# A change to a kernel

A Trainium2 kernel in raw Bass. Each change is traced through the code before it is run; then its result is given, and at the end why.

## The inputs

From the reference program:

~~~python
kernel_name = 'mk_xattn_ffn_d4_seqx_r8_3b9916'
~~~

The reference program's inputs, by name, type and shape:

~~~text
x: float32 [8, 128, 128]
ctx_1024: float32 [8, 128, 128]
mask_Bx1xSxS2_ik1: int32 [8, 1, 128, 128]
L0_xattn_w_q: float32 [128, 128]
L0_xattn_b_q: float32 [128]
L0_xattn_w_k: float32 [128, 128]
L0_xattn_b_k: float32 [128]
L0_xattn_w_v: float32 [128, 128]
L0_xattn_b_v: float32 [128]
L0_xattn_w_o: float32 [128, 128]
L0_xattn_b_o: float32 [128]
L0_ffn_sg: float32 [352, 128]
L0_ffn_su: float32 [352, 128]
L0_ffn_sd: float32 [128, 352]
L0_ffn_rg: float32 [7, 352, 128]
L0_ffn_ru: float32 [7, 352, 128]
L0_ffn_rd: float32 [7, 128, 352]
L0_ffn_wr: float32 [7, 128]
L0_ffn_rb: float32 [7]
L1_xattn_Wv: float32 [8, 8]
L1_xattn_Wk: float32 [8, 8]
L1_xattn_Wq: float32 [8, 8]
L1_xattn_Wo: float32 [128, 128]
L1_xattn_bo: float32 [128]
L1_ffn_Wr: float32 [128, 8]
L1_ffn_Wg: float32 [8, 128, 512]
L1_ffn_Wu: float32 [8, 128, 512]
L1_ffn_Wd: float32 [8, 512, 128]
L2_xattn_Wq: float32 [128, 128]
L2_xattn_Wk: float32 [128, 128]
L2_xattn_Wv: float32 [128, 128]
L2_xattn_bv: float32 [128]
L2_xattn_Wo: float32 [128, 128]
L2_xattn_bo: float32 [128]
L2_ffn_gate_w: float32 [128, 8]
L2_ffn_gate_b: float32 [8]
L2_ffn_w1: float32 [8, 128, 512]
L2_ffn_b1: float32 [8, 512]
L2_ffn_w2: float32 [8, 512, 128]
L2_ffn_b2: float32 [8, 128]
L3_xattn_qkv_w: float32 [384, 128]
L3_xattn_qkv_b: float32 [384]
L3_xattn_sa_out_w: float32 [128, 128]
L3_xattn_sa_out_b: float32 [128]
L3_xattn_in_proj_w: float32 [384, 128]
L3_xattn_in_proj_b: float32 [384]
L3_xattn_mha_out_w: float32 [128, 128]
L3_xattn_mha_out_b: float32 [128]
L3_xattn_lin1_w: float32 [512, 128]
L3_xattn_lin1_b: float32 [512]
L3_xattn_lin2_w: float32 [128, 512]
L3_xattn_lin2_b: float32 [128]
L3_xattn_ln1_g: float32 [128]
L3_xattn_ln1_b: float32 [128]
L3_xattn_ln2_g: float32 [128]
L3_xattn_ln2_b: float32 [128]
L3_xattn_ln3_g: float32 [128]
L3_xattn_ln3_b: float32 [128]
L3_ffn_router_w: float32 [8, 128]
L3_ffn_w1: float32 [8, 128, 256]
L3_ffn_w2: float32 [8, 256, 128]
~~~

## The kernel

This version passes the check below. Parts that the changes do not touch are left out, as marked.

~~~python
import concourse.bass as bass
from concourse import mybir
from contextlib import ExitStack
import numpy as np
F32 = mybir.dt.float32
F32R = mybir.dt.float32r
BF16 = mybir.dt.bfloat16
I32 = mybir.dt.int32
U32 = mybir.dt.uint32
ALU = mybir.AluOpType
ACT = mybir.ActivationFunctionType
AX = mybir.AxisListType
B, S, D = 8, 128, 128
LAYERS = 4
HEAD_DIM = [8, 8, 8, 16]
# ... lines 16 to 19 left out
EXPERTS = 8
DENSE = "dense"
CHUNKS = {0: 3, 1: 4, 2: 4, DENSE: 4, 3: 2}
GATED = {0: True, 1: True, 2: False, DENSE: False, 3: False}
# ... lines 24 to 29 left out
QC, KC, VC, OC, RC = 0, 512, 1024, 1152, 1280
# ... lines 31 to 34 left out
WEIGHT_PARTS = 4
IDENT, MASKS, LAM, IOTA, PICK, TILE, CONST_COLS = 0, 128, 384, 389, 397, 405, 413
LAM_Q, LAM_K, LAM_Q3, LAM_K3, LAM_ROW = range(5)
def expert_cols(kind):
# ... lines 39 to 137 stand in the diff
    ordinal, per_kind = {}, {}
    for step in steps:
        ordinal[step] = per_kind.get(step[0], 0)
        per_kind[step[0]] = ordinal[step] + 1
    TRANSPOSES = ("xT", "fT", "oT", "tT", "vT", "yT")
    SMALL = TRANSPOSES + ("query", "key", "value", "maxT", "mix", "out", "self_qkv", "self_out",
                          "route", "shareT", "weigh", "merge", "down")
    UNITS = ("scores0", "scores1", "expscores0", "expscores1")
# ... lines 146 to 153 stand in the diff
            bank_number = 2 + turn[0] % 2
            turn[0] += 1
        elif feeding:
# ... lines 157 to 163 left out
    READ = {"query": "query_split", "key": "key_split", "value": "value_copy", "maxT": "max_merge",
# ... lines 165 to 168 left out
    def read_count(step):
        kind = step[0]
        if kind in ("scores0", "scores1", "expscores0", "expscores1"):
            same = [u for u in units if u[0][:-1] == kind[:-1]]
            return same.index(step) + 1
        return ordinal[step] + 1
    dscratch = nc.dram_tensor("head_major_scratch", (16, B, S, 8), F32, kind="Internal").ap()
    with ExitStack() as stack:
        def sb(name, shape, dtype):
            return stack.enter_context(nc.sbuf_tensor(name, [shape[0], int(np.prod(shape[1:]))], dtype))[:, :]
        arena = {}
        def shared(name, shape, dtype, phase):
            at = arena.setdefault(phase, arena["base"])
            arena[phase] = at + 4 * shape[1]
            assert arena[phase] <= arena["base"] + ARENA_BYTES
            return nc.alloc_sbuf_tensor_at(name, shape, dtype, offset=at)[:, :]
        def split3(ap, a):
            return ap.rearrange("p (a c) -> p a c", a=a)
        sems = {}
# ... lines 188 to 208 left out
        bias = sb("bias_rows", [128, BIAS_COLS], F32R)
        raw = [sb(f"raw{i}", [128, RAW_COLS], F32) for i in range(2)]
        exp_w = [(sb(f"expert_hi{i}", [128, 1536], F32R), sb(f"expert_lo{i}", [128, 1536], F32R))
                 for i in range(2)]
        const = sb("const", [128, CONST_COLS], F32)
# ... lines 214 to 220 stand in the diff
        norms = split3(sb("norms", [128, 6 * D], F32), 6)
        mask1 = split3(sb("mask1", [128, B * S], BF16), B)
# ... lines 223 to 226 left out
        norm_x = [sb(f"norm_x{i}", [128, D], F32) for i in range(2)]
        norm_f = [sb(f"norm_f{i}", [128, D], F32) for i in range(2)]
        turned = {t: [(sb(f"{t}_hi{i}", [128, 128], F32R), sb(f"{t}_lo{i}", [128, 128], F32R))
# ... lines 230 to 251 stand in the diff
        expert_sum = sb("expert_sum", [128, B * 128], F32)
# ... lines 253 to 258 stand in the diff
        final_sum = split3(sb("final_sum_x", [128, 4 * D], F32), 4)
        final_norm = sb("final_norm_x", [128, D], F32)
        self_qkv = [sb(f"self_qkv_x{i}", [128, 384], F32) for i in range(2)]
        self_prod = sb("self_prod", [128, D], F32)
        self_s = [sb(f"self_s{i}", [128, 8], F32) for i in range(2)]
        self_v = [sb(f"self_v{i}", [128, D], F32) for i in range(2)]
        logits = split3(sb("logits_x", [128, B * EXPERTS], F32), B)
        top = split3(sb("top", [128, B * 8], F32), B)
        top_at = split3(sb("top_at", [128, B * 8], U32), B)
# ... lines 268 to 283 left out
        def small_of(step):
            return small[small_bank[step]]
# ... lines 286 to 295 left out
        summed = [s for s in steps if s[0] == "add_expert" and s[1] != DENSE and s[2] > 0]
        def sum_count(step):
            return summed.index(step) + 1
# ... lines 299 to 301 left out
        def source(t, l, b):
            k = ordinal[(t, l, b)]
            if t == "xT":
                if l < 3:
                    return norm_x[k % 2], "pre_norm", ordinal[("pre_norm", l, b)] + 1
                return x1[:, b, :], "mid_norm", b + 1
            if t == "tT":
                return tgt[:, b, :], "pre_norm", ordinal[("pre_norm", l, b)] + 1
            if t == "vT":
# ... lines 311 to 317 stand in the diff
            return norm_f[k % 2], "post_norm", k + 1
        def target(t, l, b):
            if t in ("fT", "yT"):
                return tuple(a[:, S * b:S * b + S] for a in ffn_in)
# ... lines 322 to 333 left out
        def part_of(item, part):
            cols = columns(item)
            edge = [(cols * i // WEIGHT_PARTS + 7) // 8 * 8 for i in range(WEIGHT_PARTS)] + [cols]
            return edge[part], edge[part + 1]
        def parts(item):
# ... lines 339 to 344 stand in the diff
            def load_item(i):
                kind, which = items[i]
                cols = columns(items[i])
                if i >= 2:
                    sp.wait_ge(sems["weights_split"], WEIGHT_PARTS * (i - 1))
# ... lines 350 to 354 left out
                sp.dma_start(raw[i % 2][:, 0:cols], src).then_inc(sems[f"raw{i % 2}"], 16)
# ... lines 356 to 358 left out
            sp.dma_start(probs[1][:, 0:B * S], ctx_in).then_inc(sems["loads_ctx"], 16)
            load_item(1)
            for step in steps:
# ... lines 362 to 364 left out
                if what == "shuffle_store":
                    _, l, b = step
                    sp.wait_ge(sems["mix_norm"], b + 1)
# ... lines 368 to 381 stand in the diff
                    sp.dma_start(x_out[:, 512 * n:512 * n + 512],
                                 x[:, 4 * n:4 * n + 4, :].rearrange("p b d -> p (b d)")).then_inc(sems["stored"], 16)
            sp.wait_ge(sems["stored"], 32)
        @block.gpsimd
        def _(pool):
            own = [0]
            def chain(instruction):
                own[0] += 1
                instruction.then_inc(sems["pool_own"], 1)
                pool.wait_ge(sems["pool_own"], own[0])
# ... lines 392 to 398 left out
            for step in steps:
                what = step[0]
                if what == "weights":
                    _, i, part = step
                    item = items[i]
                    hi, lo = parts(item)
                    a, z = part_of(item, part)
                    if part == 0:
                        pool.wait_ge(sems[f"raw{i % 2}"], 16 * (i // 2 + 1))
# ... lines 408 to 414 stand in the diff
                        sems["weights_split"], 1)
                    if i == 0 and part == WEIGHT_PARTS - 1:
# ... lines 417 to 419 left out
                if what == "add_expert" and step in summed:
                    _, kind, e, n = step
                    y = ordinal[step]
                    total = expert_sum[:, 512 * n:512 * n + 512]
# ... lines 424 to 430 stand in the diff
                    pool.wait_ge(sems["variance"], count)
                    if count == 1:
# ... lines 433 to 435 left out
        def _(act):
            act.wait_ge(sems["loads_ctx"], 16)
            act.activation(ctx[0], probs[1][:, 0:B * S], ACT.Copy).then_inc(sems["context_hi"], 1)
            act.wait_ge(sems["loads_bias"], 16)
            act.activation(bias, probs[0][:, 0:BIAS_COLS], ACT.Copy).then_inc(sems["const_rows"], 1)
            for step in steps:
                what = step[0]
                if what.endswith("_split") and what[:-6] in TRANSPOSES:
# ... lines 444 to 447 left out
                    if t == "xT" and (l, b) >= (0, 4):
                        act.wait_ge(sems["query"], 2 * (l * (B // 2) + b // 2 - 1))
                    if t in ("tT", "vT", "oT") and k >= 2:
                        user = {"tT": "self_qkv", "vT": "self_out", "oT": "out"}[t]
                        act.wait_ge(sems[user], k - 1)
                    act.activation(hi, small_of((t, l, b))[:, 0:128], ACT.Copy).then_inc(sems[f"{t}_hi"], 1)
                elif what in ("query_split", "key_split"):
# ... lines 455 to 463 stand in the diff
                    k = ordinal[step]
                    act.wait_ge(sems["value"], k + 1)
                    if k == 0:
                        act.wait_ge(sems["constants"], 1)
                    if k >= 2:
                        act.wait_ge(sems["mix"], k - 1)
                    d = HEAD_DIM[l]
                    to = split3((values3 if l == 3 else values)[par(l, b)], 128 // d)[:, :, 0:d]
                    act.activation(to, split3(small_of(("value", l, b))[:, 0:128], 128 // d),
                                   ACT.Copy).then_inc(sems["value_copy"], 1)
                elif what in ("exp0", "exp1"):
                    _, l, b = step
                    half = int(what[-1])
                    unit = (f"expscores{half}", l, b)
# ... lines 478 to 480 left out
                        act.wait_ge(sems["mix"], k - 1)
# ... lines 482 to 503 left out
                    act.wait_ge(sems["weigh"], k + 1)
                    if k >= 2:
                        act.wait_ge(sems["add_expert"], ordinal[("down", *weighs[k - 2][1:])] + 1)
                    act.activation(weight[k % 2], small_of(step), ACT.Copy).then_inc(sems["weigh_copy"], 1)
                elif what == "up":
# ... lines 509 to 515 left out
                    else:
                        if j >= 3:
                            act.wait_ge(sems["hidden_lo"], k - 2)
# ... lines 519 to 522 left out
                elif what == "hidden_split":
                    _, kind, e, n, c = step
                    k, j = chunk_ordinal(kind, e, n, c), local_chunk(kind, e, n, c)
                    if GATED[kind]:
                        y = ordinal[("down", kind, e, n)]
# ... lines 528 to 533 stand in the diff
        def _(dve):
            own = [0]
            def chain(instruction):
                own[0] += 1
                instruction.then_inc(sems["dve_own"], 1)
                dve.wait_ge(sems["dve_own"], own[0])
            norm_count = [0]
            pending = {}
            def statistics(key, src):
                i = norm_count[0] % 4
                norm_count[0] += 1
                pending[key] = i, norm_count[0]
                chain(dve.bn_stats(stats[i], src))
                chain(dve.bn_aggr(moments[i], stats[i]))
                dve.tensor_scalar(var_eps[i], moments[i][:, 1:2], EPS, None, ALU.add).then_inc(sems["variance"], 1)
            def normalize(key, out, src):
                i, count = pending.pop(key)
                dve.wait_ge(sems["rstd"], count)
                return dve.tensor_scalar(out, src, moments[i][:, 0:1], rstd[i], ALU.subtract, ALU.mult)
# ... lines 553 to 560 left out
                    dve.wait_ge(sems["merged"], ordinal[("merge", l - 1, n)] + 1)
            for i in range(2):
                dve.memset(max_parts[i].bitcast(F32), 0.0)
                dve.memset(values[i], 1.0)
                last = dve.memset(values3[i], 1.0)
# ... lines 566 to 578 left out
            for step in steps:
                what = step[0]
                if what.endswith("_split") and what[:-6] in TRANSPOSES:
# ... lines 582 to 585 left out
                    dve.tensor_tensor(lo, small_of((t, l, b))[:, 0:128], hi.bitcast(F32), ALU.subtract).then_inc(
                        sems[f"{t}_lo"], 1)
                elif what in ("query_split", "key_split"):
# ... lines 589 to 595 stand in the diff
                        if pair >= 2 and part == 0:
# ... lines 597 to 606 stand in the diff
                    _, l, b = step
                    x_ready(l, b)
                    statistics(step[1:], x[:, b, :])
                elif what == "pre_norm":
# ... lines 611 to 618 left out
                    normalize(step[1:], out, x[:, b, :]).then_inc(sems["pre_norm"], 1)
                elif what in ("max0", "max1"):
                    _, l, b = step
                    half = int(what[-1])
                    unit = (f"scores{half}", l, b)
# ... lines 624 to 626 left out
                elif what == "max_split":
# ... lines 628 to 631 left out
                        dve.wait_ge(sems["maxT"], k - 1)
                    heads = 128 // HEAD_DIM[l] // 4
                    m = split3(neg_max[k % 2][:, 0:4 * heads], heads)
                    to = max_parts[k % 2].rearrange("p (s j r) -> p j s r", s=4, j=heads)
# ... lines 636 to 640 left out
                        sems["max_split"], 1)
                elif what == "max_merge":
                    _, l, b = step
                    k = attn_ordinal(l, b)
                    dve.wait_ge(sems["maxT"], k + 1)
# ... lines 646 to 648 left out
                    dve.tensor_tensor(query_max[k % 2], queries(l, b).bitcast(F32),
                                      split3(small_of(("maxT", l, b)), 4), ALU.add).then_inc(sems["max_merge"], 1)
                elif what == "mix_norm":
                    _, l, b = step
                    k = attn_ordinal(l, b)
                    d = HEAD_DIM[l]
# ... lines 655 to 661 stand in the diff
                        dve.wait_ge(sems[f"shuffled{b % 2}"], 16 * (B // 2))
# ... lines 663 to 669 stand in the diff
                    k = ordinal[step]
                    dve.wait_ge(sems["out"], k + 1)
                    got = small_of(("out", l, b))[:, 0:128]
                    if l < 3:
                        dve.tensor_tensor(x[:, b, :], x[:, b, :], got, ALU.add).then_inc(sems["residual"], 1)
                    else:
                        dve.tensor_tensor(cross_sum[b % 2], x1[:, b, :], got, ALU.add).then_inc(sems["residual"], 1)
                elif what == "cross_stats":
                    _, l, b = step
                    dve.wait_ge(sems["residual"], ordinal[("residual", l, b)] + 1)
# ... lines 680 to 683 left out
                    affine(x2[:, b, :], 1).then_inc(sems["cross_norm"], 1)
# ... lines 685 to 702 left out
                elif what == "mid_stats":
                    _, l, b = step
                    dve.wait_ge(sems["self_out"], b + 1)
                    dve.tensor_tensor(mid_sum[b % 2], tgt[:, b, :], small_of(("self_out", l, b))[:, 0:128],
                                      ALU.add).then_inc(sems["self_residual"], 1)
                    dve.wait_ge(sems["self_residual"], b + 1)
                    statistics(("mid", b), mid_sum[b % 2])
                elif what == "mid_norm":
                    _, l, b = step
                    chain(normalize(("mid", b), x1[:, b, :], mid_sum[b % 2]))
                    affine(x1[:, b, :], 0).then_inc(sems["mid_norm"], 1)
                elif what == "final_stats":
                    _, l, b = step
                    dve.wait_ge(sems["merged"], ordinal[("merge", DENSE, b // 4)] + 1)
                    statistics(("final", b), final_sum[:, b % 4, :])
                elif what == "final_norm":
                    _, l, b = step
                    chain(normalize(("final", b), final_norm, final_sum[:, b % 4, :]))
                    chain(affine(final_norm, 2))
                    dve.tensor_tensor(x[:, b, :], x[:, b, :], final_norm, ALU.add).then_inc(sems["final_sum"], 1)
                elif what == "post_stats":
                    _, l, b = step
                    if l < 3:
                        dve.wait_ge(sems["residual"], ordinal[("residual", l, b)] + 1)
                    else:
                        dve.wait_ge(sems["final_sum"], b + 1)
# ... lines 729 to 735 left out
                elif what == "route":
                    l = step[1]
                    k = ordinal[step]
                    dve.wait_ge(sems["route"], k + 1)
                    dve.tensor_copy(logits, split3(small_of(step)[:, 0:64], B)).then_inc(sems["logits"], 1)
                    dve.wait_ge(sems["logits"], k + 1)
                    for b in range(B):
                        last = dve.max(top[:, b, :], logits[:, b, :])
                    chain(last)
                    for b in range(B):
                        last = dve.max_index(top_at[:, b, :], top[:, b, :], logits[:, b, :])
# ... lines 747 to 774 left out
                        dve.wait_ge(sems["shareT"], k)
# ... lines 776 to 780 left out
                    dve.wait_ge(sems["shareT"], k + 1)
# ... lines 782 to 792 left out
                            dve.wait_ge(sems["hidden_lo"], k - 2)
                        dve.tensor_tensor(hid[j % 3], gate[j % 3], bank((2 * j + 1) % 4), ALU.mult).then_inc(
                            sems["hidden"], 1)
                elif what == "hidden_split":
# ... lines 797 to 799 left out
                    hi = hid_hi[y % 2][:, 512 * c:512 * c + 512]
                    if GATED[kind]:
                        dve.wait_ge(sems["hidden_hi"], k + 1)
                    else:
# ... lines 804 to 809 stand in the diff
                        dve.wait_ge(sems["down"], y - 1)
                    dve.tensor_tensor(hid_lo[y % 2][:, 512 * c:512 * c + 512], hid[j % 3], hi.bitcast(F32),
                                      ALU.subtract).then_inc(sems["hidden_lo"], 1)
                elif what == "add_expert":
                    _, kind, e, n = step
                    y = ordinal[step]
                    dve.wait_ge(sems["down"], y + 1)
                    got = small_of(("down", *step[1:]))
                    total = expert_sum[:, 512 * n:512 * n + 512]
                    if e == 0 and (kind != 0):
                        order = (0, 1, 2, DENSE, 3)
                        dve.wait_ge(sems["merge"], ordinal[("merge", order[order.index(kind) - 1], n)] + 1)
                    if kind == DENSE:
                        dve.tensor_scalar(total, got, out_bias[:, 8:9], None, ALU.add).then_inc(
                            sems["add_expert"], 1)
                        continue
                    k = ordinal[("weigh", *step[1:])]
                    dve.wait_ge(sems["weigh_copy"], k + 1)
# ... lines 828 to 838 stand in the diff
                    else:
                        dve.tensor_tensor(to, weight[k % 2], got, ALU.mult).then_inc(sems["add_expert"], 1)
                elif what == "merge":
                    _, kind, n = step
                    dve.wait_ge(sems["merge"], ordinal[step] + 1)
                    got = split3(small_of(step), 4)
                    if kind == DENSE:
                        if n:
                            dve.wait_ge(sems["final_sum"], 4)
                        dve.tensor_tensor(final_sum, x2[:, 4 * n:4 * n + 4, :], got, ALU.add).then_inc(
                            sems["merged"], 1)
                    else:
                        tiles = x[:, 4 * n:4 * n + 4, :]
                        dve.tensor_tensor(tiles, tiles, got, ALU.add).then_inc(sems["merged"], 1)
        @block.tensor
        def _(pe):
# ... lines 855 to 864 left out
            def free_small(step):
                before = small_before[step]
                if before is not None:
                    pe.wait_ge(sems[READ[before[0]]], read_count(before))
            def free_unit(step):
                i = unit_at[step]
                if i >= 2:
                    before = units[i - 2]
                    pe.wait_ge(sems[READ[before[0]]], read_count(before))
            def bias_rows(l, a, z):
                return bias[32 * l:32 * l + 2, a:z]
# ... lines 876 to 889 left out
            for step in steps:
                what = step[0]
                if what in TRANSPOSES:
                    _, l, b = step
                    src, sem, value = source(*step)
# ... lines 895 to 897 left out
                elif what == "query":
                    _, l, pair, part = step
                    pe.wait_ge(sems["xT_lo"], ordinal[("xT", l, 2 * pair + 1)] + 1)
                    free_small(step)
                    to = split3(small_of(step), 2)
                    for i in range(2):
                        a = QC + 128 * (2 * part + i)
                        row = (bias_rows(l, a, a + 128), ones[32 * l:32 * l + 2, 0:256]) if l in (0, 3) else None
                        last = product(to[:, i, :], cut(att[l], a, a + 128), turned["xT"][pair % 2], row)
                    last.then_inc(sems["query"], 1)
                elif what == "key":
                    _, l, s, n = step
                    if s == 0 and n == 0:
                        pe.wait_ge(sems["weights_split"], split_count(("attention", l)))
# ... lines 912 to 918 stand in the diff
                    product(small_of(step)[:, 0:128], cut(ctx, S * b, S * b + S), cut(att[l], VC, VC + 128),
                            token_row(l, VC, VC + 128) if l != 1 else None).then_inc(sems["value"], 1)
                elif what in ("scores0", "scores1"):
                    _, l, b = step
                    half = int(what[-1])
                    q, k = queries(l, b), key_stack[:, :, S * b:S * b + S]
                    pe.wait_ge(sems["query_split"], 2 * (l * (B // 2) + b // 2 + 1))
                    pe.wait_ge(sems["key_split"], 8 * l + 4 * (b // 4) + 4)
# ... lines 927 to 929 left out
                    to = unit_of(step).rearrange("p (j s k) -> p j s k", j=2, s=4)
# ... lines 931 to 934 left out
                    for s in range(4):
                        for jj in range(2):
                            r = rows(l, 2 * half + jj)
                            last = pe.matmul(to[:, jj, s, :], q[r, s, :], k[r, s, :], start=(l == 3), stop=True,
                                             skip_group_check=True)
                    last.then_inc(sems["scores"], 1)
                elif what == "maxT":
                    _, l, b = step
                    k = attn_ordinal(l, b)
                    pe.wait_ge(sems["max_split"], k + 1)
                    free_small(step)
                    to, parts_ = split3(small_of(step), 4), split3(max_parts[k % 2], 4)
                    for s in range(4):
                        last = pe.matmul(to[:, s, :], parts_[:, s, :], ident_r, start=True, stop=True)
                    last.then_inc(sems["maxT"], 1)
                elif what in ("expscores0", "expscores1"):
                    _, l, b = step
                    half = int(what[-1])
                    q, k = query_max[par(l, b)], key_stack[:, :, S * b:S * b + S]
                    pe.wait_ge(sems["max_merge"], attn_ordinal(l, b) + 1)
# ... lines 955 to 972 left out
                    pe.wait_ge(sems["value_copy"], k + 1)
# ... lines 974 to 979 left out
                    last.then_inc(sems["mix"], 1)
# ... lines 981 to 1007 left out
                    last.then_inc(sems["route"], 1)
# ... lines 1009 to 1013 left out
                              start=True, stop=True).then_inc(sems["shareT"], 1)
# ... lines 1015 to 1019 left out
                              start=True, stop=True).then_inc(sems["weigh"], 1)
# ... lines 1021 to 1023 left out
                        pe.wait_ge(sems["add_expert"], ordinal[("down", DENSE, 0, n)] + 1)
                    else:
                        pe.wait_ge(sems["summed"], sum_count(("add_expert", kind, EXPERTS - 1, n)))
# ... lines 1027 to 1031 left out
                    last.then_inc(sems["merge"], 1)
# ... lines 1033 to 1068 left out
                    pe.wait_ge(sems["hidden_lo"], chunk_ordinal(kind, e, n, CHUNKS[kind] - 1) + 1)
# ... lines 1070 to 1076 left out
                    last.then_inc(sems["down"], 1)
# ... lines 1078 to 1153 left out
        ones = bias[32 * l:32 * l + 2, KC:KC + 512].reshape(2, 4, 32 // d, 4, d)
# ... lines 1155 to 1190 left out
~~~

## The check

Each version is built for the chip and then run in the instruction-level simulator with its race detector on. The run must end, and the outputs must be finite and agree with the reference within bounds. A version can fail by a data race, a semaphore race, a deadlock, NaN or inf, wrong values, a read of memory that it has not written, or a refusal by the build. The simulator fills memory that was never written with NaN and refuses most reads of bytes that still belong to an earlier tile.

## Change 1, to the kernel above

~~~diff
--- before.py
+++ after.py
@@ -39,99 +39,135 @@
     return CHUNKS[kind] * 128 * (3 if GATED[kind] else 2)
 EXPERT_LIST = [(kind, e) for kind in (0, 1, 2, DENSE, 3) for e in range(N_EXPERTS[kind])]
 def build_schedule():
-    project = [(-7, "value"), (-6.8, "value_copy")]
-    enter = [(-7.5, "xT"), (-6, "xT_split")]
-    first = [(-9.5, "pre_stats"), (-8, "pre_norm")]
-    heads = [(-2, "scores0"), (-1.5, "max0"), (-1, "scores1"), (0, "max1"), (0.5, "max_split"),
-             (1.8, "maxT"), (2.6, "max_merge"), (3.2, "expscores0"), (4, "exp0"),
-             (4.2, "expscores1"), (5, "exp1"), (6.5, "mix"), (7.5, "mix_norm")]
-    leave = [(9, "oT"), (10.1, "oT_split"), (12, "out"), (13.2, "residual")]
-    last = [(14, "post_stats"), (15.5, "post_norm"), (17, "fT"), (18.1, "fT_split")]
-    inner = [(-29, "pre_stats"), (-27.5, "pre_norm"), (-26, "tT"), (-25, "tT_split"),
-             (-23, "self_qkv"), (-22.5, "self_copy"), (-21.8, "self_dot"), (-21, "self_exp"),
-             (-20.5, "self_value"), (-18.2, "vT"), (-17.1, "vT_split"), (-15, "self_out"),
-             (-14.2, "self_residual"), (-13.5, "mid_stats"), (-12, "mid_norm")]
+    PERIOD = {0: 12.0, 1: 12.0, 2: 12.0, 3: 9.0}
+    enter = [(-30, "pre_stats"), (-28.5, "pre_norm"), (-26.5, "xT"), (-25.5, "xT_split")]
+    heads = [(-10, "scores0"), (-9, "max0"), (-8.7, "scores1"), (-7.8, "max1"), (-6.5, "max_split"),
+             (-4.6, "maxT"), (-4, "max_merge"), (-6.9 + 10, "expscores0"), (4, "exp0"), (4.2, "expscores1"),
+             (5, "exp1"), (6.4, "value"), (6.8, "value_copy"), (11.9, "mix"), (13.2, "mix_norm")]
+    leave = [(15.5, "oT"), (16.6, "oT_split"), (18, "out"), (19.2, "residual")]
+    last = [(20, "post_stats"), (21.5, "post_norm"), (23, "fT"), (24.1, "fT_split")]
+    inner = [(-49, "pre_stats"), (-47.5, "pre_norm"), (-46, "tT"), (-45, "tT_split"),
+             (-43, "self_qkv"), (-42.5, "self_copy"), (-41.8, "self_dot"), (-41, "self_exp"),
+             (-40.5, "self_value"), (-38.2, "vT"), (-37.1, "vT_split"), (-35, "self_out"),
+             (-34.2, "self_residual"), (-33.5, "mid_stats"), (-32, "mid_norm"), (-26.5, "xT"), (-25.5, "xT_split")]
     one = [s for s in heads if s[1] not in ("scores1", "max1", "expscores1", "exp1")]
-    tables = {
-        (0, "heads"): project + first + enter + heads + [(8, "shuffle_store")],
-        (0, "leave"): [(7, "shuffle_load")] + leave + last,
-        (1, "all"): project + first + enter + heads + leave + last,
-        (2, "all"): project + first + enter + heads + leave + last,
-        (3, "all"): project + inner + enter + one + leave
-        + [(14, "cross_stats"), (15.5, "cross_norm"), (17, "yT"), (18.1, "yT_split")],
-    }
-    steps, items = [], []
-    def weights(item):
+    tables = {0: enter + heads + [(14, "shuffle_store")],
+              1: enter + heads + leave + last,
+              2: enter + heads + leave + last,
+              3: inner + one + leave + [(20, "cross_stats"), (21.5, "cross_norm"), (23, "yT"), (24.1, "yT_split")]}
+    at, items = [], []
+    def add(time, *step):
+        at.append((time, step))
+    def weights(time, item, spread=0.0):
         items.append(item)
-        return [("weights", len(items) - 1, part) for part in range(WEIGHT_PARTS)]
-    def place(b, kind):
-        ahead = {s[1] for s in first + inner + enter}
-        return 0 if kind in ahead else 8.5
-    def attention(key, load=()):
-        at = [(10 * b + t + place(b, kind), kind, key[0], b) for b in range(B) for t, kind in tables[key]]
-        loads = [step for item in load for step in weights(item)]
-        at += [(1 + 2.5 * i, *step) for i, step in enumerate(loads)]
-        if "xT" in dict((kind, 0) for _, kind in tables[key]):
-            for pair in range(B // 2):
-                for part in range(2):
-                    at.append((20 * pair + 4.6 + 0.6 * part, "query", key[0], pair, part))
-                    at.append((20 * pair + 5.9 + 0.3 * part, "query_split", key[0], pair, part))
-            for n in range(2):
-                for s in range(4):
-                    at.append((-60 + 58 * n + 1.8 * s, "key", key[0], s, n))
-                    at.append((-60 + 58 * n + 1.8 * s + 1, "key_split", key[0], s, n))
-        steps.extend(tuple(s[1:]) for s in sorted(at, key=lambda s: s[0]))
-    def finish_tiles(first_tile):
+        for part in range(WEIGHT_PARTS):
+            add(time + part * spread, "weights", len(items) - 1, part)
+    def attention(l, keys, half_ready, all_ready, start, load=()):
+        unit = PERIOD[l] / 10
+        zero = start + 10 * unit
+        for b in range(B):
+            for t, kind in tables[l]:
+                if b == B - 1 and t > 5:
+                    t = 6.4 + (t - 11.9) * 0.75 if t > 10 else 5 + (t - 5) * 0.5
+                time = zero + unit * (10 * b + t)
+                ready = half_ready if b < B // 2 else all_ready
+                if time < ready + 0.1:
+                    time = ready + 0.1 + 0.001 * (time - zero + 200)
+                add(time, kind, l, b)
+        for pair in range(B // 2):
+            for part in range(2):
+                time = zero + unit * (20 * pair - 13.5 + 0.6 * part)
+                time = max(time, start - 1.9 + 0.6 * part)
+                add(time, "query", l, pair, part)
+                add(time + 0.7, "query_split", l, pair, part)
+        for s in range(4):
+            add(keys + 0.02 + 0.9 * s, "key", l, s, 0)
+            add(keys + 0.02 + 0.9 * s + 0.85, "key_split", l, s, 0)
+            add(zero + unit * (6 * s - 3), "key", l, s, 1)
+            add(zero + unit * (6 * s - 2), "key_split", l, s, 1)
+        for i, item in enumerate(load):
+            weights(zero + 12 * i, item, 3)
+        end = max(time for time, step in at if step[0] in ("fT_split", "yT_split", "shuffle_store"))
+        scores_end = max(time for time, step in at if step[0] in ("expscores0", "expscores1"))
+        return scores_end, end
+    def leave_first(start):
+        at_tile = [(0, "oT"), (1, "oT_split"), (3, "out"), (4, "residual"), (4.5, "post_stats"),
+                   (6.5, "post_norm"), (8, "fT"), (9, "fT_split")]
+        add(start, "shuffle_load", 0, 0)
+        add(start + 0.1, "shuffle_load", 0, 1)
+        for b in range(B):
+            for t, kind in at_tile:
+                add(start + 3 + 2 * b + t, kind, 0, b)
+        return start + 3 + 2 * (B - 1) + 9
+    def finish_tiles(start, first_tile):
         table = [(0, "final_stats"), (2.5, "final_norm"), (4.5, "post_stats"), (7, "post_norm"),
                  (8, "fT"), (9, "fT_split")]
-        at = [(2 * b + t, kind, 3, b) for b in range(first_tile, first_tile + 4) for t, kind in table]
-        steps.extend(tuple(s[1:]) for s in sorted(at, key=lambda s: s[0]))
-    def feed_forward(kind):
+        for i in range(4):
+            for t, kind in table:
+                add(start + 1.2 * (2 * i + t), kind, 3, first_tile + i)
+        return start + 1.2 * 15
+    def feed_forward(kind, start, all_ready):
         units = [(e, n) for e in range(N_EXPERTS[kind]) for n in range(2)]
-        before = None
-        def down(e, n):
+        if len(units) > 2:
+            units[1], units[2] = units[2], units[1]
+        up_time = 1.28 if GATED[kind] else 0.64
+        down_time = 0.64 * CHUNKS[kind]
+        before, t, merged = None, start, []
+        def down(t, e, n):
+            add(t, "down", kind, e, n)
+            x = EXPERT_LIST.index((kind, e)) + 2
+            if n == 1 and x < len(EXPERT_LIST) and EXPERT_LIST[x][0] in ((kind,) if kind == 2 else (kind, 3)):
+                weights(t + 0.01, ("expert", x))
+            return t + down_time
+        def finish(t, e, n):
             if kind != DENSE:
-                steps.append(("weigh", kind, e, n))
-            steps.append(("down", kind, e, n))
-            steps.append(("add_expert", kind, e, n))
-            x = EXPERT_LIST.index((kind, e)) + 2
-            if n == 1 and x < len(EXPERT_LIST) and EXPERT_LIST[x][0] in (kind, 3) and (kind != 2):
-                steps.extend(weights(("expert", x)))
-            elif n == 1 and kind == 2 and EXPERT_LIST[x][0] == 2:
-                steps.extend(weights(("expert", x)))
+                add(t, "weigh", kind, e, n)
+            add(t + 0.02, "add_expert", kind, e, n)
             if e == N_EXPERTS[kind] - 1:
-                steps.append(("merge", kind, n))
-            if kind == DENSE:
-                finish_tiles(4 * n)
-            if kind == 3 and e == EXPERTS - 1:
-                steps.append(("store", n))
+                merge = t + (3.8 if kind != DENSE else 0.03)
+                add(merge, "merge", kind, n)
+                merged.append(merge + 0.02)
+                if kind == 3:
+                    add(merge + 0.01, "store", n)
+            return t + (0.25 if kind != DENSE else 0)
         for i, (e, n) in enumerate(units):
+            if i == (2 if kind != DENSE else 1):
+                t = max(t, all_ready + 0.1)
+                if kind != DENSE:
+                    add(t, "route", kind)
+                    add(t + up_time + 0.5, "shareT", kind)
+                    t += 0.9
             for c in range(CHUNKS[kind]):
-                steps.append(("up", kind, e, n, c))
+                add(t, "up", kind, e, n, c)
+                t += up_time
                 if before is not None:
-                    steps.append(("hidden_split", kind, *before))
+                    add(t - 0.01, "hidden_split", kind, *before)
                 before = (e, n, c)
                 if c == 1 and i:
-                    down(*units[i - 1])
-            if i == 0 and kind != DENSE:
-                steps.append(("route", kind))
-                steps.append(("shareT", kind))
-        steps.append(("hidden_split", kind, *before))
-        down(*units[-1])
-    def experts(*which):
-        return [("expert", EXPERT_LIST.index(x)) for x in which]
-    steps.extend(weights(("attention", 0)))
-    attention((0, "heads"), [("attention", 1), *experts((0, 0), (0, 1))])
-    attention((0, "leave"))
-    feed_forward(0)
-    attention((1, "all"), [("attention", 2), *experts((1, 0), (1, 1))])
-    feed_forward(1)
-    attention((2, "all"), [("attention", 3), *experts((2, 0), (2, 1))])
-    feed_forward(2)
-    attention((3, "all"), experts((DENSE, 0), (3, 0)))
-    feed_forward(DENSE)
-    feed_forward(3)
-    return steps, items
+                    t = down(t, *units[i - 1])
+                if c == CHUNKS[kind] - 1 and i >= 2:
+                    t = finish(t, *units[i - 2])
+        add(t + 0.01, "hidden_split", kind, *before)
+        t = keys = finish(t + 0.02, *units[-2])
+        t = down(t + 4, *units[-1])
+        t = finish(t + 0.5, *units[-1])
+        return keys, merged[0], t, merged[-1]
+    weights(-100, ("attention", 0))
+    _, end = attention(0, -10, -60, -60, 0, [("attention", 1), ("expert", 0), ("expert", 1)])
+    end_first = leave_first(end + 0.1)
+    keys, half, done, merged = feed_forward(0, end + 3 + 15 + 0.5, end_first)
+    for l in (1, 2, 3):
+        kind = DENSE if l == 3 else l
+        first = EXPERT_LIST.index((kind, 0))
+        loads = [("expert", first), ("expert", first + 1)]
+        if l < 3:
+            loads.insert(0, ("attention", l + 1))
+        scores_end, end = attention(l, keys, half, merged, done + 2, loads)
+        keys, half, done, merged = feed_forward(kind, scores_end + 1, end)
+    middle = finish_tiles(half + 0.1, 0)
+    end = finish_tiles(max(merged + 0.1, middle - 1.2 * 7), 4)
+    feed_forward(3, middle + 0.1, end)
+    return [step for _, step in sorted(at, key=lambda s: s[0])], items
 def fused_layers(nc, x_in, ctx_in, mask_in, att_w, expert_w, bias_in, hidden_bias_in, norm_in,
                  const_in, x_out):
     steps, items = build_schedule()
@@ -146,8 +182,13 @@
     units = [s for s in steps if s[0] in UNITS]
     unit_at = {s: i for i, s in enumerate(units)}
     small_bank, small_before, held, turn, feeding = {}, {}, {}, [0, 0, 0], False
+    rounded_turn, rounded_before = {}, {}
     for s in steps:
-        feeding = s[0] == "up" or (feeding and s[0] not in ("key", "value"))
+        feeding = s[0] == "up" or (feeding and s[0] != "scores0")
+        if s[0] in ("query", "key"):
+            i = len(rounded_turn)
+            rounded_turn[s] = i % 2
+            rounded_before[s] = list(rounded_turn)[i - 2] if i >= 2 else None
         if s[0] not in SMALL:
             continue
         if s[0] == "down":
@@ -214,7 +255,7 @@
         const16 = sb("const16", [128, 384], BF16)
         ident_r = sb("ident_r", [128, 128], F32R)
         pick = split3(sb("pick", [128, 8 * 128], F32R), 8)
-        ones = sb("ones", [128, 512], F32R)
+        ones = sb("ones", [128, 256], F32R)
         minus_half = sb("minus_half", [128, 1], F32)
         hidden_bias = sb("hidden_bias", [128, 36 + 9], F32)
         out_bias = hidden_bias[:, 36:45]
@@ -230,22 +271,24 @@
                       for i in range(2)] for t in ("oT", "tT", "vT")}
         turned["xT"] = [(sb(f"xT_hi{i}", [128, 256], F32R), sb(f"xT_lo{i}", [128, 256], F32R)) for i in range(2)]
         ffn_in = sb("ffn_in_hi", [128, B * S], F32R), sb("ffn_in_lo", [128, B * S], F32R)
+        key_stack = split3(shared("key_stack", [128, 4 * B * S], F32R, "attention"), 4)
         query_stack = [split3(shared(f"query_stack{i}", [128, 1024], F32R, "attention"), 4) for i in range(2)]
         query_max = [split3(shared(f"query_max{i}", [128, 512], F32R, "attention"), 4) for i in range(2)]
-        key_stack = split3(shared("key_stack", [128, 4 * B * S], F32R, "attention"), 4)
-        rounded = tuple(shared(f"rounded_{w}", [128, 512], F32R, "attention") for w in ("q", "k"))
+        rounded = [sb(f"rounded{i}", [128, 512], F32R) for i in range(2)]
         values = [sb(f"values{i}", [128, 16 * 9], F32) for i in range(2)]
         values3 = [sb(f"values_wide{i}", [128, 8 * 17], F32) for i in range(2)]
         neg_max = [sb(f"neg_max{i}", [128, 16], F32) for i in range(2)]
         max_parts = [sb(f"max_parts{i}", [128, 512], F32R) for i in range(2)]
-        recip = sb("recip", [128, 16], F32)
+        recip = [sb(f"recip{i}", [128, 16], F32) for i in range(2)]
         mixed = [sb(f"mixed{i}", [128, D], F32) for i in range(2)]
-        unshuffled = [sb(f"unshuffled_x{i}", [128, D], F32) for i in range(2)]
-        hid_hi = [shared(f"hidden_hi{i}", [128, 2048], F32R, "ffn") for i in range(2)]
-        hid_lo = [shared(f"hidden_lo{i}", [128, 2048], F32R, "ffn") for i in range(2)]
-        probs = [shared(f"probs{i}", [128, 2048], F32, "attention") for i in range(2)]
+        hid_hi, hid_lo = [[], []]
+        hid_hi.append(shared("hidden_hi0", [128, 2048], F32R, "ffn"))
+        hid_lo.append(shared("hidden_lo0", [128, 2048], F32R, "ffn"))
         hid = [shared(f"hidden{i}", [128, 512], F32, "ffn") for i in range(3)]
         gate = [shared(f"gate{i}", [128, 512], F32, "ffn") for i in range(3)]
+        hid_hi.append(shared("hidden_hi1", [128, 2048], F32R, "ffn"))
+        hid_lo.append(shared("hidden_lo1", [128, 2048], F32R, "ffn"))
+        probs = [shared(f"probs{i}", [128, 2048], F32, "attention") for i in range(2)]
         weight = [shared(f"weight{i}", [128, 512], F32, "ffn") for i in range(2)]
         weighed = [shared(f"weighed{i}", [128, 512], F32, "ffn") for i in range(2)]
         share_rows = shared("share_rows_x", [128, B * 128], F32R, "ffn")
@@ -253,6 +296,7 @@
         tgt = split3(sb("tgt", [128, B * D], F32), B)
         x1 = split3(sb("x1", [128, B * D], F32), B)
         mask_raw = x1.rearrange("p b d -> p (b d)").bitcast(I32)
+        unshuffled = tgt
         x2 = tgt
         mid_sum = [sb(f"mid_sum{i}", [128, D], F32) for i in range(2)]
         cross_sum = [sb(f"cross_sum{i}", [128, D], F32) for i in range(2)]
@@ -311,7 +355,7 @@
                 return self_v[b % 2], "self_value", b + 1
             if t == "oT":
                 if l == 0:
-                    return unshuffled[b % 2], f"unshuffled{b % 2}", 16 * (b // 2 + 1)
+                    return unshuffled[:, b, :], f"unshuffled{b // 4}", 16
                 return mixed[par(l, b)], "mix_norm", ordinal[("mix_norm", l, b)] + 1
             if t == "yT":
                 return x2[:, b, :], "cross_norm", b + 1
@@ -339,6 +383,10 @@
             return att[item[1]] if item[0] == "attention" else exp_w[item[1] % 2]
         def split_count(item):
             return WEIGHT_PARTS * (items.index(item) + 1)
+        def last_mix(kind, e, n):
+            y, l = ordinal[("down", kind, e, n)], 3 if kind == DENSE else kind
+            first = [ordinal[s] for s in steps if s[0] == "down" and s[1] == kind][1]
+            return B * (l + 1) if y == first and kind != 3 else None
         block = stack.enter_context(nc.Block())
         @block.sync
         def _(sp):
@@ -368,14 +416,13 @@
                     sp.dma_start(dscratch[:, b, :, :].rearrange("h q d -> q h d"),
                                  split3(mixed[b % 2], 16)).then_inc(sems[f"shuffled{b % 2}"], 16)
                 if what == "shuffle_load":
-                    _, l, b = step
-                    if b == 0:
+                    n = step[2]
+                    if n == 0:
                         sp.wait_ge(sems["shuffled0"], 16 * (B // 2))
                         sp.wait_ge(sems["shuffled1"], 16 * (B // 2))
-                    if b >= 2:
-                        sp.wait_ge(sems["oT_ps"], b - 1)
-                    flat = dscratch.rearrange("h b q d -> (h b q d)").rearrange("(t s c) -> t s c", s=S, c=D)
-                    sp.dma_start(unshuffled[b % 2], flat[b]).then_inc(sems[f"unshuffled{b % 2}"], 16)
+                    flat = dscratch.rearrange("h b q d -> (h b q d)").rearrange("(t s c) -> s t c", s=S, c=D)
+                    sp.dma_start(unshuffled[:, 4 * n:4 * n + 4, :], flat[:, 4 * n:4 * n + 4, :]).then_inc(
+                        sems[f"unshuffled{n}"], 16)
                 if what == "store":
                     n = step[1]
                     sp.wait_ge(sems["merged"], ordinal[("merge", 3, n)] + 1)
@@ -408,7 +455,7 @@
                         if item[0] == "attention" and item[1] >= 2:
                             pool.wait_ge(sems["route"], item[1] - 1)
                         if item[0] == "expert" and item[1] >= 2:
-                            pool.wait_ge(sems["down"], 2 * (item[1] - 1))
+                            pool.wait_ge(sems["down"], ordinal[("down", *EXPERT_LIST[item[1] - 2], 1)] + 1)
                     w = raw[i % 2][:, a:z]
                     chain(pool.tensor_scalar(hi[:, a:z], w, 1.0, 1.0, ALU.mult, ALU.mult))
                     pool.tensor_tensor(lo[:, a:z], w, hi[:, a:z].bitcast(F32), ALU.subtract).then_inc(
@@ -424,7 +471,7 @@
                     pool.wait_ge(sems["add_expert"], y + 1)
                     if sum_count(step) > 2:
                         pool.wait_ge(sems["summed"], sum_count(step) - 2)
-                    pool.tensor_tensor(total, total, weighed[y % 2], ALU.add).then_inc(sems["summed"], 1)
+                    pool.tensor_tensor(total, total, weighed[sum_count(step) % 2], ALU.add).then_inc(sems["summed"], 1)
                 if what.endswith("_stats"):
                     i = count % 4
                     count += 1
@@ -455,9 +502,10 @@
                     w = what[:-6]
                     k = ordinal[(w, *step[1:])]
                     act.wait_ge(sems[w], k + 1)
-                    if k >= 1:
-                        act.wait_ge(sems[what], k)
-                    act.activation(rounded[w == "key"], small_of((w, *step[1:])), ACT.Copy).then_inc(
+                    before = rounded_before[(w, *step[1:])]
+                    if before is not None:
+                        act.wait_ge(sems[READ[before[0]]], read_count(before))
+                    act.activation(rounded[rounded_turn[(w, *step[1:])]], small_of((w, *step[1:])), ACT.Copy).then_inc(
                         sems[f"{w}_round"], 1)
                 elif what == "value_copy":
                     _, l, b = step
@@ -528,6 +576,8 @@
                         act.wait_ge(sems["hidden"], k + 1)
                         if c == 0 and y >= 2:
                             act.wait_ge(sems["down"], y - 1)
+                        if c == 0 and last_mix(kind, e, n) is not None:
+                            act.wait_ge(sems["mix"], last_mix(kind, e, n))
                         act.activation(hid_hi[y % 2][:, 512 * c:512 * c + 512], hid[j % 3], ACT.Copy).then_inc(
                             sems["hidden_hi"], 1)
         @block.vector
@@ -589,7 +639,7 @@
                     w, l, which, part = what[:-6], *step[1:]
                     k = ordinal[(w, *step[1:])]
                     dve.wait_ge(sems[f"{w}_round"], k + 1)
-                    got = small_of((w, *step[1:]))
+                    got, temp = small_of((w, *step[1:])), rounded[rounded_turn[(w, *step[1:])]]
                     column = lam((LAM_Q if w == "query" else LAM_K) + (2 if l == 3 else 0))
                     if w == "query":
                         pair = l * (B // 2) + which
@@ -597,10 +647,9 @@
                             dve.wait_ge(sems["max_merge"], 2 * (pair - 1))
                             dve.wait_ge(sems["maxT"], 2 * (pair - 1))
                         to = query_stack[pair % 2][:, 2 * part:2 * part + 2, :]
-                        got, temp = split3(got, 2), split3(rounded[0], 2)
+                        got, temp = split3(got, 2), split3(temp, 2)
                     else:
                         to = key_stack[:, which, 512 * part:512 * part + 512]
-                        temp = rounded[1]
                     dve.scalar_tensor_tensor(to, temp.bitcast(F32), column, got, ALU.mult, ALU.add).then_inc(
                         sems[what], 1)
                 elif what == "pre_stats":
@@ -655,7 +704,9 @@
                     heads = 128 // d
                     got = split3(small_of(("mix", l, b))[:, 0:heads * (d + 1)], heads)
                     dve.wait_ge(sems["mix"], k + 1)
-                    chain(dve.reciprocal(recip[:, 0:heads].unsqueeze(2), got[:, :, d:d + 1]))
+                    if k >= 2:
+                        dve.wait_ge(sems["mix_norm"], k - 1)
+                    chain(dve.reciprocal(recip[k % 2][:, 0:heads].unsqueeze(2), got[:, :, d:d + 1]))
                     if l == 0 and b >= 2:
                         dve.wait_ge(sems[f"shuffled{b % 2}"], 16 * (b // 2))
                     elif l == 1 and b < 2:
@@ -663,7 +714,7 @@
                     elif l > 0:
                         dve.wait_ge(sems["oT_ps"], k - 1)
                     dve.tensor_tensor(split3(mixed[k % 2], heads), got[:, :, 0:d],
-                                      recip[:, 0:heads].unsqueeze(2).to_broadcast([128, heads, d]),
+                                      recip[k % 2][:, 0:heads].unsqueeze(2).to_broadcast([128, heads, d]),
                                       ALU.mult).then_inc(sems["mix_norm"], 1)
                 elif what == "residual":
                     _, l, b = step
@@ -804,6 +855,8 @@
                         dve.wait_ge(sems["activated"], k + 1)
                         if c == 0 and y >= 2:
                             dve.wait_ge(sems["down"], y - 1)
+                        if c == 0 and last_mix(kind, e, n) is not None:
+                            dve.wait_ge(sems["mix"], last_mix(kind, e, n))
                         dve.tensor_copy(hi, hid[j % 3]).then_inc(sems["hidden_hi"], 1)
                         dve.wait_ge(sems["hidden_hi"], k + 1)
                     if c == 0 and y >= 2:
@@ -828,11 +881,9 @@
                     if e == 0:
                         to = total
                     else:
-                        to = weighed[y % 2]
-                        if e > 1 or n:
-                            before = sum_count(step) - 2
-                            if before > 0:
-                                dve.wait_ge(sems["summed"], before)
+                        to = weighed[sum_count(step) % 2]
+                        if sum_count(step) > 2:
+                            dve.wait_ge(sems["summed"], sum_count(step) - 2)
                     if kind == 2:
                         dve.scalar_tensor_tensor(to, got, out_bias[:, e:e + 1], weight[k % 2], ALU.add,
                                                  ALU.mult).then_inc(sems["add_expert"], 1)
@@ -912,7 +963,8 @@
                     free_small(step)
                     a = KC + 128 * s
                     product(small_of(step), cut(att[l], a, a + 128), cut(ctx, 512 * n, 512 * n + 512),
-                            (bias_rows(l, a, a + 128), ones[32 * l:32 * l + 2, :])).then_inc(sems["key"], 1)
+                            (bias_rows(l, a, a + 128),
+                             ones[32 * l:32 * l + 2, 0:256].unsqueeze(1).to_broadcast([2, 2, 256]))).then_inc(sems["key"], 1)
                 elif what == "value":
                     _, l, b = step
                     free_small(step)
~~~

### Trace

**1. The hunks, in order.**
- `build_schedule`: each step gets a time and one global sort gives the order. Expert units 1 and 2 swap; `weigh`/`add_expert` trail `down`; the dense `merge` and `finish_tiles` become separate timed groups.
- `feeding` ends at `scores0`. `rounded_turn`/`rounded_before` are new.
- `ones` shrinks from 512 to 256 columns.
- Arena: `key_stack` first, `hid_hi0`/`hid_lo0` first in "ffn", `hid_hi1`/`hid_lo1` after `gate`. `rounded` becomes two plain buffers, `recip` two buffers, `unshuffled = tgt`.
- `oT` source for layer 0 and `shuffle_load`: two half loads on `unshuffled0`/`unshuffled1`.
- `last_mix`: new waits on `mix` in both `hidden_split` branches.
- `weights` wait on `down`; `weighed` indexed by `sum_count`.
- `key` bias row: a broadcast of `ones`.

**2. Arena in bytes per partition.** Attention: `key_stack` 0–16384, `query_stack` to 24576, `query_max` to 28672, `probs` 28672–45056. Ffn: `hid_hi0`/`hid_lo0` 0–16384, `hid` to 22528, `gate` to 28672, `hid_hi1`/`hid_lo1` 28672–45056. Can feed-forward overwrite live `probs`? `hid_hi1` is used by odd `y`; the first odd unit of each kind has y = 1, 17, 33, 49, and `last_mix` returns 8, 16, 24, 32 there. The writer of `hid_hi` waits for `mix` before c = 0, and `hid_lo` follows `hidden_hi`. Kind 3 (y from 50) comes after the dense unit y = 49, which already waited. `hid` and `gate` lie over `query_stack`/`query_max`; `up` follows the last `expscores` on the tensor queue, where the Trainium skill (TensorE page) says matmuls complete in program order. Closed.

**3. The reverse direction.** Keys n = 0 of the next layer are written to 0–16384 while the last unit may still run. The last units are y = 15, 31, 47, all odd, hence `hid_hi1`. Keys come at `keys + 0.02`, after `add_expert` of `units[-2]`, which waits on that unit's `down` on the vector queue. Closed.

**4. `rounded` turns.** A deadlock would need the split of entry i to precede the split of i-2 on the scalar queue. Layer 1, with start s: queries at s-1.9, s-1.3, then s+19.8, s+20.52; splits 0.7 later. Late keys at s+8.4, s+15.6, s+22.8, s+30, splits 1.2 later. Early keys lie 0.9 apart with splits 0.85 later. At most two entries are open, and the third waits for the vector read of its buffer. Closed.

**5. Two downs open.** Does `down` of unit i-1, emitted before `weigh` of unit i-2, stop on its own bank? `bank_number = 2 + turn[0] % 2` gives two banks, so it needs the read of unit i-3, and `finish` of i-3 came at the end of unit i-1. Closed.

**6. `weighed` and `summed`.** With units (0,0), (1,0), (0,1), (1,1), (2,0), the summed steps are (1,0), (1,1), (2,0), (2,1), so tile groups still alternate. `if sum_count(step) > 2:` waits for the former user of the slot, and `expert_sum[n]` is next touched two counts later. Closed.

**7. `shuffle_load` and `oT`.** Each half load is the only increment printed on `unshuffled{n}`, 16, and both follow the full shuffled counts. `tgt` gets its layer 3 content much later. Closed on the printed lines.

**8. `ones`.** The row operand is `[2, 2, 256]`, 512 moving elements against 512 output columns, with a zero step outside. Its writer and the body of `product` are left out, so the operand's acceptance and the width of the source in the write cannot be settled.

**9. Dense `merge` against `finish_tiles`.** The two halves share `final_sum` (four tiles, index `b % 4`). The vector code for the second half is
`if n: dve.wait_ge(sems["final_sum"], 4)`,
and the printed increment is in `final_norm`, on the same vector queue: `.then_inc(sems["final_sum"], 1)`. The wait is satisfiable only if four `final_norm` steps stand before `("merge", DENSE, 1)` in the vector order. The old schedule placed `finish_tiles(0)` whole before the second `down`. Is that still so?

Dense units are (0,0) and (0,1): `ordinal[("down", DENSE, 0, n)]` and the single `experts((DENSE, 0), ...)` item show one expert. No `finish` happens inside the loop since i never reaches 2. Afterwards, let K be the time at which `finish(t + 0.02, *units[-2])` acts; for DENSE it returns K unchanged.
- `merge` n = 0: K + 0.03; `merged[0]` = K + 0.05.
- `down` of (0,1): K + 4; returns K + 4 + 0.64·4 = K + 6.56.
- `finish(t + 0.5, ...)`: acts at K + 7.06; `add_expert` K + 7.08; `merge` n = 1 at K + 7.09.

`half` is `merged[0]`, so `finish_tiles(half + 0.1, 0)` starts at K + 0.15. `final_norm` for tile i lies at K + 0.15 + 1.2·(2i + 2.5):
- tile 0: K + 3.15
- tile 1: K + 5.55
- tile 2: K + 7.95
- tile 3: K + 10.35

So in `sorted(at, ...)` the order is `final_norm` 0, 1, then `merge` DENSE 1, then `final_norm` 2, 3.

**10. Values at the wait.** The vector stream reaches `merge` DENSE 1 after two `final_norm` steps: `final_sum` = 2. It waits for 4. The third and fourth increments belong to tiles 2 and 3, later in the same instruction stream, which does not pass the wait. No other printed line increments `final_sum`, and other engines would stop in turn: the tensor queue waits for later vector results. Nothing in `finish_tiles` clamps this: `max(merged + 0.1, middle - 1.2 * 7)` moves only tiles 4–7. The stop holds on every schedule.

**11. Possible earlier failures.** A clamped step is moved to ready + 0.1 plus about 0.15–0.25; steps of one tile in the clamped range are at least 0.45 apart, so their order survives. `recip[k % 2]` waits for `mix_norm` k - 1, the former reader. The two `last_mix` waits need `mix` steps that stand earlier in the tensor order or come from engines not blocked by them: the first `hidden_split` of the second unit comes after several `up` chunks, and tile 7 is compressed to finish near `scores_end`. The unit-bank hand-over lines for `up` are left out.

**12. Weighing.** The certain fault is the vector queue waiting at `merge` DENSE 1 for increments placed after it on that same queue. The remaining risks, the `ones` operand and hidden bank waits, are only possible. The forecast is a stop in the dense layer after layer 3, with `final_sum` at 2 of 4.

Verdict before the run: it deadlocks (chance of passing: 4 in 100).

### Result

The version deadlocked.

~~~text
DeadlockException: Deadlock detected!
simulate(): machine quiescent with 36 timeline(s) still parked — deadlock:
  core 0 I-12074: parked on SemWait { wait: SyncWait { sync_type: semaphore, id: 125, ant_name: Some("post_norm"), wait_mode: sem_ge_imm, wait_value: Some(25), wait_reg: None }, receive_overhead_ns: 12 }
  core 0 I-162: parked on SemWait { wait: SyncWait { sync_type: semaphore, id: 119, ant_name: Some("weights_split"), wait_mode: sem_ge_imm, wait_value: Some(128), wait_reg: None }, receive_overhead_ns: 0 }
  core 0 I-2750: parked on SemWait { wait: SyncWait { sync_type: semaphore, id: 176, ant_name: Some("fT_ps"), wait_mode: sem_ge_imm, wait_value: Some(25), wait_reg: None }, receive_overhead_ns: 8 }
  core 0 I-6140: parked on SemWait { wait: SyncWait { sync_type: semaphore, id: 172, ant_name: Some("final_sum"), wait_mode: sem_ge_imm, wait_value: Some(4), wait_reg: None }, receive_overhead_ns: 7 }
[cut]
~~~

## Trying a fix

Steps 9 and 10 found it. The vector queue is I-6140, waiting for `final_sum` 4 at dense `merge` 1; `post_norm` 25 and `fT_ps` 25 are the first layer 3 tile. The message is cut. The merge needs a time after `final_norm` 3 and outside any open `fT`.

~~~diff
--- before.py
+++ after.py
@@ -125,5 +125,5 @@
             add(t + 0.02, "add_expert", kind, e, n)
             if e == N_EXPERTS[kind] - 1:
-                merge = t + (3.8 if kind != DENSE else 0.03)
+                merge = t + (3.8 if kind != DENSE else 0.03 + 4.4 * n)
                 add(merge, "merge", kind, n)
                 merged.append(merge + 0.02)
~~~

The second dense merge moves to K + 11.49, behind `final_norm` 3 at K + 10.35. It also lies between `fT_split` of tile 0, K + 10.95, and `fT` of tile 1, K + 12.15, so no transpose holds a small bank. Tiles 4 to 7 start at K + 11.61, and their statistics still reuse slots after the earlier normalizations. A race or wrong values that the stop hid remain the main risk. Chance of passing: 72 in 100.

The patched version passed the check.

The run confirms that the retimed merge lets the whole check end with agreeing outputs; the patched version was not run on a chip. The patch cures the fault and keeps the vector wait. It gives up the earlier start of tiles 4 to 7, now K + 11.61 where the change had K + 9.75. That an open `fT` must be avoided is a guess, since the small-bank lines are left out, and no run tested it alone.

## Why change 1 failed

An in-order queue can pass a wait only if the increments it counts come from elsewhere or stand earlier on that queue. The rule comes from the program's own order. In the passing kernel `finish_tiles(4 * n)` was appended right after each dense merge, so four `final_norm` steps preceded the second one.

A chip would hang too (not run): the Trainium skill's page on debugging hangs lists unsatisfiable waits as a cause.

The trace in hindsight. The forecast was right. Step 9 decided it and step 10 drew the count; both recount correctly, and the message names that wait. Step 8's doubt about the `ones` operand rested on left-out lines; the patched version leaves that operand alone and passes. Step 11's reason for the order of clamped steps is false: a step clamped to 0.15 or more past `ready + 0.1` can sort behind the next step of its tile when that step lies just past `ready + 0.1` and is not clamped, and a spacing of 0.45 does not rule this out. The passing run shows only that no swap broke the patched version. Step 11 left the hand-over of the unit banks open because its lines are left out, and step 7 closed only on the printed lines; the patched version passes without touching either place.

To carry over. When a schedule is rebuilt from times, check each wait whose increments come from the same in-order queue: every increment it counts must sort before it, which here means comparing the second merge with all four `final_norm` times.
